# A change to a kernel

A Trainium2 kernel in Tile for eight cores. Each change is traced through the code before it is run; then its result is given, and at the end why.

## The inputs

From the reference program:

~~~python
kernel_name = 'mk_xattn_ffn_d1_seqx_r4_2a7713'
~~~

The reference program's inputs, by name, type and shape, before any split over the cores:

~~~text
x: bfloat16 [2, 1024, 256]
ctx_1024: bfloat16 [2, 64, 256]
L0_xattn_W1: bfloat16 [256, 256]
L0_xattn_b1: bfloat16 [256]
L0_xattn_W2: bfloat16 [256, 256]
L0_xattn_b2: bfloat16 [256]
L0_xattn_gamma: bfloat16 [256]
L0_xattn_beta: bfloat16 [256]
L0_ffn_Wr: bfloat16 [8, 256]
L0_ffn_W1: bfloat16 [8, 1024, 256]
L0_ffn_W2: bfloat16 [8, 256, 512]
~~~

## The kernel

This version passes the check below.

~~~python
from contextlib import ExitStack
from concourse import mybir
from concourse.libnrt import PhysicalAddress, logical_to_physical_core_id
from concourse.kernels.custom_comms.operand import get_peer_info
BF = mybir.dt.bfloat16
F32 = mybir.dt.float32
U32 = mybir.dt.uint32
ACT = mybir.ActivationFunctionType
ALU = mybir.AluOpType
ET = mybir.EngineType
GROUP = [list(range(8))]
NCH = 4
CAP = 128
LIMIT = CAP
def input_shard_spec():
    return {
        "x": (None, ("core_a", "core_b", "hbm"), None),
        "L0_ffn_W1": (("core_a", "core_b", "hbm"), None, None),
        "L0_ffn_W2": (("core_a", "core_b", "hbm"), None, None),
    }
def kernel(tc, ins, outs):
    nc = tc.nc
    V, S, G, T = nc.vector, nc.scalar, nc.gpsimd, nc.tensor
    out = outs[0]
    TT = range(2)
    with ExitStack() as es:
        pool = es.enter_context(tc.sbuf_pool(name="sb", bufs=1))
        wk = es.enter_context(tc.sbuf_pool(name="wk", bufs=2))
        hk = es.enter_context(tc.sbuf_pool(name="hk", bufs=4))
        pp = es.enter_context(tc.psum_pool(name="pp", bufs=8))
        es.enter_context(tc.manual_schedule(engines={ET.PE, ET.DVE, ET.Activation, ET.Pool, ET.SP}))
        def ps(shape, dt=F32):
            return pp.tile(shape, dt, name="ps")
        w1n = pool.tile([128, 8, 256], BF, name="w1n")
        w2n = pool.tile([128, 2, 512], BF, name="w2n")
        x_sb = pool.tile([128, 2, 256], BF, name="x_sb")
        ctx_sb = pool.tile([128, 256], BF, name="ctx_sb")
        w1x = pool.tile([128, 2, 256], BF, name="w1x")
        w2x = pool.tile([128, 2, 256], BF, name="w2x")
        rows = [pool.tile([1, 256], BF, name=f"row{i}") for i in range(4)]
        gb = [pool.tile([128, 256], BF, name=f"gb{i}") for i in range(2)]
        wr_sb = pool.tile([8, 256], BF, name="wr_sb")
        ld = nc.sync.dma_start
        ld(out=x_sb[:], in_=ins["x"].rearrange("t p c -> p t c"))
        nc.scalar.dma_start(out=ctx_sb[:], in_=ins["ctx_1024"].rearrange("b u c -> (b u) c"))
        ld(out=w1n[:], in_=ins["L0_ffn_W1"][0].rearrange("(t p) c -> p t c", p=128))
        ld(out=w2n[:], in_=ins["L0_ffn_W2"][0].rearrange("(t p) f -> p t f", p=128))
        for i, k in enumerate(("gamma", "beta", "b1")):
            ld(out=rows[i][:], in_=ins["L0_xattn_" + k][None, :])
        ld(out=w1x[:], in_=ins["L0_xattn_W1"].rearrange("(t p) c -> p t c", p=128))
        ld(out=rows[3][:], in_=ins["L0_xattn_b2"][None, :])
        ld(out=w2x[:], in_=ins["L0_xattn_W2"].rearrange("(t p) c -> p t c", p=128))
        ones_b = pool.tile([128, 128], BF, name="ones_b")
        V.memset(ones_b[:], 1.0)
        cst = pool.tile([128, 3], F32, name="cst")
        for i, v in enumerate((1.0, -0.5, 0.5)):
            V.memset(cst[:, i:i + 1], v)
        ones_f = pool.tile([128, 128], F32, name="ones_f")
        V.memset(ones_f[:], 1.0)
        warm = pool.tile([128, 1], F32, name="warm")
        S.activation(out=warm[:], in_=cst[:, 0:1], func=ACT.Exp)
        ident = pool.tile([128, 128], BF, name="ident")
        G.affine_select(out=ident[:], in_=ones_b[:], pattern=[[-1, 128]], compare_op=ALU.is_equal, fill=0.0, base=0, channel_multiplier=1)
        tri = pool.tile([128, 128], BF, name="tri")
        G.affine_select(out=tri[:], in_=ones_b[:], pattern=[[1, 128]], compare_op=ALU.is_gt, fill=0.0, base=0, channel_multiplier=-1)
        cum = [pool.tile([128, 128], BF, name=f"cum{t}") for t in TT]
        V.scalar_tensor_tensor(out=cum[0][:], in0=ident[:], scalar=-128.0, in1=tri[:], op0=ALU.mult, op1=ALU.add)
        V.scalar_tensor_tensor(out=cum[1][:], in0=ident[:], scalar=128.0, in1=tri[:], op0=ALU.mult, op1=ALU.subtract)
        G.dma_start(out=wr_sb[:], in_=ins["L0_ffn_Wr"][:, :])
        for i, k in enumerate(("gamma", "beta")):
            G.dma_start(out=gb[i][:], in_=ins["L0_xattn_" + k][None, :].broadcast_to([128, 256]))
        ident_f = pool.tile([128, 128], F32, name="ident_f")
        G.affine_select(out=ident_f[:], in_=ones_f[:], pattern=[[-1, 128]], compare_op=ALU.is_equal, fill=0.0, base=0, channel_multiplier=1)
        iota8 = pool.tile([128, 8], F32, name="iota8")
        G.iota(iota8[:], pattern=[[1, 8]], base=0, channel_multiplier=0, allow_small_or_imprecise_dtypes=True)
        iot = [pool.tile([128, 128], BF, name=f"iot{t}") for t in TT]
        G.iota(iot[0][:], pattern=[[1, 128]], base=-128, channel_multiplier=0, allow_small_or_imprecise_dtypes=True)
        G.iota(iot[1][:], pattern=[[1, 128]], base=1, channel_multiplier=0, allow_small_or_imprecise_dtypes=True)
        D = [dict() for _ in TT]
        def wt(t, key, shape, dt=F32):
            D[t][key] = wk.tile(shape, dt, name=key)
            return D[t][key]
        def bn(t, src, key):
            st = wt(t, key + "st", [128, 6])
            V.bn_stats(out=st[:], in_=src)
        def agg(t, key):
            mv = wt(t, key + "mv", [128, 2])
            V.bn_aggr(out=mv[:], in_=D[t][key + "st"][:])
        def rstd(t, eps, key, dt=F32, power=1):
            ve = wt(t, key + "ve", [128, 1])
            V.tensor_scalar(out=ve[:], in0=D[t][key + "mv"][:, 1:2], scalar1=eps, scalar2=None, op0=ALU.add)
            rs = wt(t, key + "rs", [128, 1], dt)
            G.tensor_tensor(out=rs[:], in0=ve[:], in1=cst[:, power:power + 1], op=ALU.pow)
        def aggr(t, eps, key, *k):
            agg(t, key)
            rstd(t, eps, key, *k)
        mine = [pool.tile([128, 768], BF, name=f"mine{j}") for j in range(NCH)]
        every = [pool.tile([128, 8, 768], BF, name=f"every{j}") for j in range(NCH)]
        own = {}
        cc_es = ExitStack()
        cc1 = cc_es.enter_context(tc.collective(replica_groups=GROUP, shared_outs=[e[:] for e in every], sems=NCH))
        def own_t(j, part):
            if part == 0:
                own[j] = ps([128, 768], BF)
                for ct in range(2):
                    for vg in range(2):
                        o = (ct * 2 + vg) * 128
                        T.transpose(own[j][:, o:o + 128], w1n[:, vg * 4 + j, ct * 128:(ct + 1) * 128], ident[:])
            else:
                for ct in range(2):
                    T.transpose(own[j][:, 512 + ct * 128:512 + (ct + 1) * 128], w2n[:, ct, j * 128:(j + 1) * 128], ident[:])
        def own_send(j):
            cc1.remote_dma_broadcast_einops(every[j][:], mine[j][:], remote_sem=cc1.sems[j], repeat="R p f -> S p R f")
        dm = ps([128, 128])
        def spin(n):
            for _ in range(n):
                T.matmul(dm[:], lhsT=ones_b[:], rhs=ones_b[:], start=True, stop=True)
        x1 = [pool.tile([128, 256], F32, name=f"x1_{t}") for t in TT]
        xb = [pool.tile([128, 256], F32, name=f"xb{t}") for t in TT]
        gbc = pool.tile([128, 2, 2], F32, name="gbc")
        bcol = pool.tile([128, 2], BF, name="bcol")
        b1r = pool.tile([128, 256], BF, name="b1r")
        b2r = pool.tile([128, 256], BF, name="b2r")
        srs = [pool.tile([128, 128], BF, name=f"sr{t}") for t in TT]
        pes = [pool.tile([128, 128], BF, name=f"pe{t}") for t in TT]
        for r in (*pes, b1r, b2r, *srs):
            V.memset(r[:], 0.0)
        gw = pool.tile([128, 2, 8], F32, name="gw")
        wh = pool.tile([128, 2, 2, 8], BF, name="wh")
        xg = [pool.tile([128, 2, 2, CAP], BF, name=f"xg{pr}") for pr in range(4)]
        def attn_y(t):
            d = D[t]
            y = wt(t, "y", [128, 256], BF)
            V.scalar_tensor_tensor(out=y[:], in0=d["va"][:], scalar=d["ri"][:], in1=d["q"][:], op0=ALU.mult, op1=ALU.add)
            p = d["yTp"] = ps([128, 2, 128], BF)
            for ct in range(2):
                T.transpose(p[:, ct, :], y[:, ct * 128:(ct + 1) * 128], ident[:])
            d["yT"] = [wk.tile([128, 128], BF, name=f"yT{ct}") for ct in range(2)]
        def yt(t):
            for ct in range(2):
                S.activation(out=D[t]["yT"][ct][:], in_=D[t]["yTp"][:, ct, :], func=ACT.Copy, scale=gbc[:, 0, ct:ct + 1])
        def attn_h(t):
            d = D[t]
            p = d["hp"] = ps([128, 2, 128])
            for dt in range(2):
                for ct in range(2):
                    T.matmul(p[:, dt, :], lhsT=w1x[:, ct, dt * 128:(dt + 1) * 128], rhs=d["yT"][ct][:], start=(ct == 0 and dt == 0), stop=False, skip_group_check=True)
        def std_row(t):
            d = D[t]
            p = ps([1, 128], BF)
            T.transpose(p[:], d["brs"][:], ident[:])
            d["sr"] = srs[t]
            V.tensor_copy(srs[t][0:1, :], p[:])
        def relu(t):
            d = D[t]
            for dt in range(2):
                T.matmul(d["hp"][:, dt, :], lhsT=b1r[:, dt * 128:(dt + 1) * 128], rhs=d["sr"][:], start=False, stop=True, skip_group_check=True)
            hid = wt(t, "hid", [128, 2, 128], BF)
            S.activation(out=hid[:], in_=d["hp"][:], func=ACT.Relu)
        def z_a(t):
            d = D[t]
            z = d["z"] = ps([128, 256])
            T.matmul(z[:], lhsT=d["sr"][:], rhs=b2r[:], start=True, stop=False)
            for ct in range(2):
                T.matmul(z[:, ct * 128:(ct + 1) * 128], lhsT=d["yT"][ct][:], rhs=ident[:], start=False, stop=False, skip_group_check=True)
        def z_b(t):
            d = D[t]
            for dt in range(2):
                T.matmul(d["z"][:], lhsT=d["hid"][:, dt, :], rhs=w2x[:, dt, :], start=False, stop=(dt == 1))
        def zt_a(t):
            d = D[t]
            zt = d["zT"] = ps([128, 2, 128])
            for ct in range(2):
                T.matmul(zt[:, ct, :], lhsT=b2r[:, ct * 128:(ct + 1) * 128], rhs=d["sr"][:], start=(ct == 0), stop=False, skip_group_check=True)
                T.matmul(zt[:, ct, :], lhsT=ident[:], rhs=d["yT"][ct][:], start=False, stop=False, skip_group_check=True)
        def zt_b(t):
            d = D[t]
            for ct in range(2):
                for dt in range(2):
                    T.matmul(d["zT"][:, ct, :], lhsT=w2x[:, dt, ct * 128:(ct + 1) * 128], rhs=d["hid"][:, dt, :], start=False, stop=(dt == 1), skip_group_check=True)
            zs = wt(t, "zs", [128, 2, 128])
            S.copy(zs[:], d["zT"][:])
        def ve2(t):
            v = wt(t, "ve2", [128, 1])
            V.tensor_scalar(out=v[:], in0=D[t]["bve"][:], scalar1=1e-6, scalar2=None, op0=ALU.mult)
        def stats_z(t):
            d = D[t]
            bn(t, d["z"][:], "c")
            aggr(t, d["ve2"][:], "c")
        def xlogit(t):
            d = D[t]
            p = ps([128, 8])
            n = 0
            for src in (d["xT"], bcol):
                for i in range(2):
                    for ct in range(2):
                        l = src[:, ct, :] if src is not bcol else bcol[:, ct:ct + 1].broadcast_to([128, 128])
                        T.matmul(p[:], lhsT=l, rhs=wh[:, i, ct, :], start=(n == 0), stop=(n == 7))
                        n += 1
            xl = wt(t, "xl", [128, 8])
            S.copy(xl[:], p[:])
        def zlogit(t):
            d = D[t]
            p = d["lgp"] = ps([128, 8])
            for ct in range(2):
                T.matmul(p[:], lhsT=d["zs"][:, ct, :], rhs=gw[:, ct, :], start=(ct == 0), stop=(ct == 1))
        def x1_a(t):
            a = wt(t, "a", [128, 256])
            V.scalar_tensor_tensor(out=a[:], in0=D[t]["z"][:], scalar=D[t]["cmv"][:, 0:1], in1=gb[0][:], op0=ALU.subtract, op1=ALU.mult)
        def x1_b(t):
            d = D[t]
            V.scalar_tensor_tensor(out=x1[t][:], in0=d["a"][:], scalar=d["crs"][:], in1=xb[t][:], op0=ALU.mult, op1=ALU.add)
        def stats_x1(t):
            d = D[t]
            bn(t, x1[t][:], "d")
            aggr(t, 1e-5, "d")
        def norm(t):
            d = D[t]
            nm = wt(t, "nm", [128, 1])
            V.tensor_scalar(out=nm[:], in0=d["dmv"][:, 0:1], scalar1=d["drs"][:], scalar2=-1.0, op0=ALU.mult, op1=ALU.mult)
            xn = wt(t, "xn", [128, 256], BF)
            S.activation(out=xn[:], in_=x1[t][:], func=ACT.Identity, scale=d["drs"][:], bias=nm[:])
        def route(t):
            d = D[t]
            lg = wt(t, "lg", [128, 8])
            V.scalar_tensor_tensor(out=lg[:], in0=d["lgp"][:], scalar=d["crs"][:], in1=d["xl"][:], op0=ALU.mult, op1=ALU.add)
            yield
            m8 = wt(t, "m8", [128, 8])
            V.max(out=m8[:], in_=lg[:])
            yield
            mk = wt(t, "mk", [128, 9], BF)
            V.tensor_scalar(out=mk[:, 0:8], in0=lg[:], scalar1=m8[:, 1:2], scalar2=None, op0=ALU.is_ge)
            p = ps([128, 8])
            T.matmul(p[:], lhsT=cum[t][:], rhs=mk[:, 0:8], start=True, stop=True)
            yield
            pb = wt(t, "pb", [128, 8])
            V.tensor_copy(pb[:], p[:])
            d["sh"] = [wk.tile([128, 2, CAP], BF, name=f"sh{pr}") for pr in range(4)]
            yield
        def onehot(t, e, eng=V):
            eng.tensor_scalar(out=D[t]["sh"][e // 2][:, e % 2, :], in0=iot[t][:], scalar1=D[t]["pb"][:, e:e + 1], scalar2=None, op0=ALU.is_equal)
        def gather(pr):
            p = ps([128, 2, 2, CAP])
            e = pr * 2
            for ct in range(2):
                for t in TT:
                    T.matmul(p[:, ct, :, :], lhsT=D[t]["xn"][:, ct * 128:(ct + 1) * 128], rhs=D[t]["sh"][pr][:], start=(t == 0 and ct == 0), stop=(t == 1), skip_group_check=True)
            S.copy(xg[pr][:], p[:])
        xp = []
        spin(18)
        for t in TT:
            p = ps([128, 2, 128], BF)
            xp.append(p)
            for ct in range(2):
                T.transpose(p[:, ct, :], x_sb[:, t, ct * 128:(ct + 1) * 128], ident[:])
            wt(t, "xT", [128, 2, 128], BF)
        spin(6)
        ks = pool.tile([128, 1], F32, name="ks")
        kj = pool.tile([128, 256], BF, name="kj")
        S.activation(out=kj[:], in_=ctx_sb[:], func=ACT.Copy, scale=1.0 / 256, accum_out=ks[:])
        S.copy(D[0]["xT"][:], xp[0][:])
        S.copy(D[1]["xT"][:], xp[1][:])
        bn(0, x_sb[:, 0, :], "a")
        bn(1, x_sb[:, 1, :], "a")
        aggr(0, 1e-5, "a")
        kc = pool.tile([128, 256], BF, name="kc")
        V.tensor_scalar(out=kc[:], in0=ctx_sb[:], scalar1=ks[:], scalar2=None, op0=ALU.subtract)
        kp = ps([128, 2, 128], BF)
        for ct in range(2):
            T.transpose(kp[:, ct, :], kc[:, ct * 128:(ct + 1) * 128], ident[:])
        spin(4)
        aggr(1, 1e-5, "a")
        kct = pool.tile([128, 2, 128], BF, name="kct")
        V.tensor_scalar(out=kct[:], in0=kp[:], scalar1=1.0 / 16, scalar2=None, op0=ALU.mult)
        ws = [pool.tile([8, 1], F32, name=f"ws{i}") for i in range(2)]
        wj = pool.tile([8, 256], BF, name="wj")
        wc = [pool.tile([8, 256], F32, name=f"wc{i}") for i in range(2)]
        wg = pool.tile([8, 256], F32, name="wg")
        S.activation(out=wj[:], in_=wr_sb[:], func=ACT.Copy, scale=1.0 / 256, accum_out=ws[0][:])
        G.tensor_scalar(out=wc[0][:], in0=wr_sb[:], scalar1=ws[0][:], scalar2=None, op0=ALU.subtract)
        G.tensor_tensor(out=wg[:], in0=wc[0][:], in1=gb[0][0:8, :], op=ALU.mult)
        for t in TT:
            p = D[t]["sc"] = ps([128, 64])
            for ct in range(2):
                T.matmul(p[:], lhsT=D[t]["xT"][:, ct, :], rhs=kct[:, ct, t * 64:(t + 1) * 64], start=(ct == 0), stop=(ct == 1))
        own_t(0, 0)
        spin(8)
        own_t(0, 1)
        for t in TT:
            mx = wt(t, "mx", [128, 1])
            V.reduce_max(mx[:], D[t]["sc"][:], axis=mybir.AxisListType.X)
        for t in TT:
            d = D[t]
            nb = wt(t, "nb", [128, 1])
            V.tensor_scalar(out=nb[:], in0=d["mx"][:], scalar1=d["ars"][:], scalar2=-1.0, op0=ALU.mult, op1=ALU.mult)
            pe = pes[t]
            sm = wt(t, "sm", [128, 1])
            S.activation(out=pe[:, t * 64:(t + 1) * 64], in_=d["sc"][:], func=ACT.Exp, bias=nb[:], scale=d["ars"][:], accum_out=sm[:])
            wt(t, "pT", [128, 128], BF)
            d["pTp"] = ps([128, 128], BF)
            T.transpose(d["pTp"][:], pe[:], ident[:])
            d["va"] = ps([128, 256])
        def qn(t):
            q = wt(t, "q", [128, 256])
            V.tensor_scalar(out=q[:], in0=x_sb[:, t, :], scalar1=D[t]["amv"][:, 0:1], scalar2=D[t]["ars"][:], op0=ALU.subtract, op1=ALU.mult)
        qn(0)
        qn(1)
        for t in TT:
            ri = wt(t, "ri", [128, 1])
            V.reciprocal(ri[:], D[t]["sm"][:])
            V.tensor_copy(D[t]["pT"][:], D[t]["pTp"][:])
        S.copy(mine[0][:], own[0][:])
        for t in TT:
            T.matmul(D[t]["va"][:], lhsT=D[t]["pT"][:], rhs=kc[:], start=True, stop=True)
        gp = ps([128, 2, 2])
        for i in range(2):
            for ct in range(2):
                T.matmul(gp[:, i, ct:ct + 1], lhsT=rows[i][:, ct * 128:(ct + 1) * 128], rhs=ones_b[0:1, 0:1], start=True, stop=True)
        G.tensor_tensor(out=xb[0][:], in0=x_sb[:, 0, :], in1=gb[1][:], op=ALU.add)
        own_send(0)
        S.activation(out=wj[:], in_=wg[:], func=ACT.Copy, scale=1.0 / 256, accum_out=ws[1][:])
        attn_y(0)
        V.tensor_copy(gbc[:], gp[:])
        V.tensor_copy(bcol[:], gp[:, 1, :])
        own_t(1, 0)
        attn_y(1)
        bn(0, D[0]["y"][:], "b")
        bn(1, D[1]["y"][:], "b")
        agg(0, "b")
        agg(1, "b")
        G.tensor_tensor(out=b2r[0:1, :], in0=rows[1][:], in1=rows[3][:], op=ALU.add)
        G.tensor_scalar(out=wc[1][:], in0=wg[:], scalar1=ws[1][:], scalar2=None, op0=ALU.subtract)
        rstd(0, 1e-6, "b", BF, 2)
        rstd(1, 1e-6, "b", BF, 2)
        yt(0)
        yt(1)
        own_t(1, 1)
        S.copy(mine[1][:], own[1][:])
        p = ps([1, 256])
        T.matmul(p[:], lhsT=ones_b[0:1, 0:1], rhs=rows[2][:], start=True, stop=False)
        for ct in range(2):
            T.matmul(p[:], lhsT=bcol[:, ct:ct + 1], rhs=w1x[:, ct, :], start=False, stop=(ct == 1))
        attn_h(0)
        S.copy(b1r[0:1, :], p[:])
        attn_h(1)
        spin(2)
        std_row(0)
        p = ps([128, 2, 2, 8])
        for i in range(2):
            for ct in range(2):
                T.transpose(p[:, i, ct, :], wc[i][:, ct * 128:(ct + 1) * 128], ident_f[0:8, 0:8])
        std_row(1)
        G.tensor_tensor(out=xb[1][:], in0=x_sb[:, 1, :], in1=gb[1][:], op=ALU.add)
        own_send(1)
        relu(0)
        z_a(0)
        relu(1)
        V.tensor_copy(gw[:], p[:, 1, :, :])
        V.tensor_copy(wh[:, 0, :, :], p[:, 0, :, :])
        V.tensor_tensor(out=wh[:, 1, :, :], in0=p[:, 0, :, :], in1=wh[:, 0, :, :], op=ALU.subtract)
        z_a(1)
        z_b(0)
        zt_a(0)
        z_b(1)
        ve2(0)
        ve2(1)
        stats_z(0)
        x1_a(0)
        stats_z(1)
        zt_b(0)
        zt_a(1)
        zt_b(1)
        xlogit(0)
        xlogit(1)
        own_t(2, 0)
        zlogit(0)
        own_t(2, 1)
        zlogit(1)
        S.activation(out=warm[:], in_=cst[:, 0:1], func=ACT.Silu)
        S.copy(mine[2][:], own[2][:])
        own_t(3, 0)
        own_t(3, 1)
        S.copy(mine[3][:], own[3][:])
        spin(10)
        r0, r1 = route(0), route(1)
        x1_b(0)
        next(r0)
        x1_a(1)
        next(r0)
        bn(0, x1[0][:], "d")
        next(r0)
        x1_b(1)
        agg(0, "d")
        next(r1)
        bn(1, x1[1][:], "d")
        rstd(0, 1e-5, "d")
        next(r1)
        agg(1, "d")
        spin(6)
        next(r0)
        rstd(1, 1e-5, "d")
        own_send(2)
        next(r1)
        spin(10)
        onehot(0, 0)
        onehot(0, 1)
        norm(0)
        next(r1)
        onehot(1, 0)
        onehot(1, 1)
        xn = wt(1, "xn", [128, 256], BF)
        V.tensor_scalar(out=xn[:], in0=x1[1][:], scalar1=D[1]["dmv"][:, 0:1], scalar2=D[1]["drs"][:], op0=ALU.subtract, op1=ALU.mult)
        own_send(3)
        for t in TT:
            for e in (6, 7):
                onehot(t, e, G)
        for e in (2, 4):
            for t in TT:
                for i in range(2):
                    onehot(t, e + i)
        for j in range(NCH):
            cc1.wait_inc(cc1.sems[j], 16, acquire=[every[j][:]])
        cc_es.close()
        gs = pool.tile([128, 8], F32, name="gs")
        shT = [pool.tile([128, 2, 2, 128], BF, name=f"shT{pr}") for pr in range(4)]
        wms = []
        def gates():
            for t in TT:
                d = D[t]
                dl = wt(t, "dl", [128, 1])
                V.tensor_tensor(out=dl[:], in0=d["m8"][:, 1:2], in1=d["m8"][:, 0:1], op=ALU.subtract)
                V.tensor_scalar(out=dl[:], in0=dl[:], scalar1=d["drs"][:], scalar2=0.5, op0=ALU.mult, op1=ALU.mult)
            yield
            for t in TT:
                th = wt(t, "th", [128, 1])
                S.activation(out=th[:], in_=D[t]["dl"][:], func=ACT.Tanh)
            yield
            for t in TT:
                d = D[t]
                w1 = wt(t, "w1", [128, 1])
                V.tensor_scalar(out=w1[:], in0=d["th"][:], scalar1=0.5, scalar2=0.5, op0=ALU.mult, op1=ALU.add)
                k0 = wt(t, "k0", [128, 8])
                V.tensor_scalar(out=k0[:], in0=d["lg"][:], scalar1=d["m8"][:, 0:1], scalar2=d["th"][:], op0=ALU.is_ge, op1=ALU.mult)
            yield
            for t in TT:
                d = D[t]
                wm = wt(t, "wm", [128, 8], BF)
                V.tensor_scalar(out=d["mk"][:, 8:9], in0=d["m8"][:, 2:3], scalar1=d["m8"][:, 1:2], scalar2=256.0, op0=ALU.is_ge, op1=ALU.mult)
                V.scalar_tensor_tensor(out=wm[:], in0=d["mk"][:, 0:8], scalar=d["w1"][:], in1=d["k0"][:], op0=ALU.mult, op1=ALU.subtract)
            yield
            p = ps([128, 9])
            for t in TT:
                T.matmul(p[:], lhsT=ones_b[:], rhs=D[t]["mk"][:], start=(t == 0), stop=(t == 1))
            V.reduce_max(most[:], p[:], axis=mybir.AxisListType.X)
            V.tensor_copy(most_i[:], most[0:1, :])
            yield
            slot_gates()
            yield
            over.append(nc.values_load(most_i[:], engines=[ET.PE, ET.DVE, ET.Activation], min_val=0, max_val=65536))
            yield
        most = pool.tile([128, 1], F32, name="most")
        most_i = pool.tile([1, 1], mybir.dt.int32, name="most_i")
        over = []
        def dense():
            xT = pool.tile([128, 2, 256], BF, name="xnT")
            wd = [pool.tile([128, 8], F32, name=f"wd{t}") for t in TT]
            for t in TT:
                V.memset(acc[t][:], 0.0)
            for t in TT:
                d = D[t]
                p = ps([128, 2, 128], BF)
                for ct in range(2):
                    T.transpose(p[:, ct, :], d["xn"][:, ct * 128:(ct + 1) * 128], ident[:])
                V.tensor_copy(xT[:, :, t * 128:(t + 1) * 128], p[:])
                i8 = pool.tile([128, 8], U32, name=f"i8{t}")
                V.max_index(out=i8[:], in_max=d["m8"][:], in_values=d["lg"][:])
                i8f = pool.tile([128, 2], F32, name=f"i8f{t}")
                V.tensor_copy(i8f[:], i8[:, 0:2])
                w0 = pool.tile([128, 1], F32, name=f"w0{t}")
                V.tensor_scalar(out=w0[:], in0=d["th"][:], scalar1=-0.5, scalar2=0.5, op0=ALU.mult, op1=ALU.add)
                wa = pool.tile([128, 8], F32, name=f"wa{t}")
                V.tensor_scalar(out=wa[:], in0=iota8[:], scalar1=i8f[:, 0:1], scalar2=w0[:], op0=ALU.is_equal, op1=ALU.mult)
                V.tensor_scalar(out=wd[t][:], in0=iota8[:], scalar1=i8f[:, 1:2], scalar2=d["w1"][:], op0=ALU.is_equal, op1=ALU.mult)
                V.tensor_tensor(out=wd[t][:], in0=wd[t][:], in1=wa[:], op=ALU.add)
            hs = {}
            def up(e, j):
                h = ps([128, 2, 256])
                for vg in (1, 0):
                    for ct in range(2):
                        o = (ct * 2 + vg) * 128
                        T.matmul(h[:, vg, :], lhsT=every[j][:, e, o:o + 128], rhs=xT[:, ct, :], start=(ct == 0), stop=(ct == 1))
                sg = hk.tile([128, 256], BF, name="sgd")
                S.activation(out=sg[:], in_=h[:, 1, :], func=ACT.Silu)
                hs[e, j] = hk.tile([128, 256], BF, name="acd")
                V.tensor_tensor(out=hs[e, j][:], in0=h[:, 0, :], in1=sg[:], op=ALU.mult)
            def down(e, j):
                if j == 0:
                    hs[e] = ps([128, 2, 256])
                for t in TT:
                    T.matmul(hs[e][:, t, :], lhsT=hs[e, j][:, t * 128:(t + 1) * 128], rhs=every[j][:, e, 512:768], start=(j == 0 and t == 0), stop=(j == NCH - 1), skip_group_check=True)
                if j == NCH - 1:
                    for t in TT:
                        V.scalar_tensor_tensor(out=x1[t][:], in0=hs[e][:, t, :], scalar=wd[t][:, e:e + 1], in1=x1[t][:], op0=ALU.mult, op1=ALU.add)
            ej = [(e, j) for e in range(8) for j in range(NCH)]
            for k in range(len(ej) + 2):
                if k < len(ej):
                    up(*ej[k])
                if k >= 2:
                    down(*ej[k - 2])
        def slot_gates():
            p = ps([128, 8])
            for e in range(8):
                for t in TT:
                    T.matmul(p[:, e:e + 1], lhsT=D[t]["sh"][e // 2][:, e % 2, :], rhs=D[t]["wm"][:, e:e + 1], start=(t == 0), stop=(t == 1))
            V.tensor_copy(gs[:], p[:])
        def slot_transpose(pr):
            p = ps([128, 2, 2, 128], BF)
            for t in TT:
                for i in range(2):
                    T.transpose(p[:, t, i, :], D[t]["sh"][pr][:, i, :], ident[:])
            V.tensor_copy(shT[pr][:], p[:])
        yb = [ps([128, 2, 256]) for _ in range(3)]
        yp = [yb[e // 2][:, e % 2, :] for e in range(6)] + [ps([128, 256])[:] for _ in range(2)]
        steps = [(j, pr) for j in range(NCH) for pr in range(4)]
        acts = {}
        def first(k):
            j, pr = steps[k]
            ev = every[j]
            h = ps([128, 2, 2, CAP])
            for vg in (1, 0):
                for i in range(2):
                    for ct in range(2):
                        o = (ct * 2 + vg) * 128
                        T.matmul(h[:, vg, i, :], lhsT=ev[:, pr * 2 + i, o:o + 128], rhs=xg[pr][:, ct, i, :], start=(ct == 0), stop=(ct == 1))
            sg = hk.tile([128, 2, CAP], BF, name="sg")
            S.activation(out=sg[:], in_=h[:, 1, :, :], func=ACT.Silu)
            ac = acts[k] = hk.tile([128, 2, CAP], BF, name="ac")
            V.tensor_tensor(out=ac[:], in0=h[:, 0, :, :], in1=sg[:], op=ALU.mult)
        def second(k):
            j, pr = steps[k]
            for i in range(2):
                T.matmul(yp[pr * 2 + i], lhsT=acts[k][:, i, :], rhs=every[j][:, pr * 2 + i, 512:768], start=(j == 0 and (i == 0 or pr == 3)), stop=(j == NCH - 1), skip_group_check=True)
        acc = None
        ys = [pool.tile([128, 256], BF, name=f"ys{e}") for e in range(8)]
        def combine(pr):
            es2 = (2 * pr, 2 * pr + 1)
            for e in es2:
                if pr == 2 or e == 7:
                    V.tensor_scalar(out=ys[e][:], in0=yp[e], scalar1=gs[:, e:e + 1], scalar2=None, op0=ALU.mult)
                else:
                    S.activation(out=ys[e][:], in_=yp[e], func=ACT.Copy, scale=gs[:, e:e + 1])
        def scatter(pr, t):
            for e in (2 * pr, 2 * pr + 1):
                T.matmul(acc[t][:], lhsT=shT[pr][:, t, e % 2, :], rhs=ys[e][:], start=(e == 0), stop=(e == 7), skip_group_check=True)
        n = len(steps)
        g = gates()
        slot_transpose(0)
        gather(0)
        gather(1)
        slot_transpose(1)
        for k in range(n + 2):
            if k < n:
                first(k)
            if k < 2:
                gather(k + 2)
            if k >= 2:
                second(k - 2)
            if k > 1:
                next(g, None)
            if k in (9, 10):
                slot_transpose(k - 7)
            if k == n:
                acc = [ps([128, 256]) for _ in TT]
            if k >= n - 2:
                combine(k - (n - 2))
                if k == n:
                    scatter(0, 0)
        for pr in range(1, 4):
            scatter(pr, 0)
        for pr in range(4):
            scatter(pr, 1)
        with tc.If(over[0] > LIMIT, preferred_fallthrough_block=False):
            dense()
        o_sb = [pool.tile([128, 256], BF, name=f"o{t}") for t in TT]
        o_in = [pool.tile([128, 8, 256], BF, name=f"oin{t}") for t in TT]
        ov = out.rearrange("t (r p) c -> p t r c", p=128)
        def at(arm, r):
            k = logical_to_physical_core_id(arm.logical - arm.logical % 8 + r, arm.node_id_4, trn_type="TRN2")
            return PhysicalAddress.from_phys(k, node_id=arm.node_id_4)
        def total(t):
            V.tensor_tensor(out=o_sb[t][:], in0=acc[t][:], in1=x1[t][:], op=ALU.add)
        with tc.collective(replica_groups=GROUP, shared_outs=[o[:] for o in o_in], sems=2) as cc:
            for arm in tc.SwitchCoreId([ET.Pool, ET.SP, ET.DVE], n=256):
                r = arm.logical % 8
                to = get_peer_info(arm.pa, at(arm, 0))
                n_in = sum(get_peer_info(at(arm, q), at(arm, 0)).peer_dma_mask.bit_count() for q in range(1, 8))
                if not r:
                    cc.wait_entry_barrier(synchronizes=[o[:] for o in o_in])
                for t in TT:
                    total(t)
                    if r:
                        cc.remote_dma(o_in[t][:, r, :], o_sb[t][:], remote_sem=cc.sems[t], pid=to.peer_pid, routing_id=to.peer_routing_id, dma_engine_mask=to.peer_dma_mask)
                    else:
                        nc.sync.dma_start(out=ov[:, t, 0, :], in_=o_sb[t][:])
                if not r:
                    for t in TT:
                        cc.wait_inc(cc.sems[t], n_in, acquire=[o_in[t][:]])
                        nc.sync.dma_start(out=ov[:, t, 1:8, :], in_=o_in[t][:, 1:8, :])
~~~

## The check

Each version is built for the chip and then run in the instruction-level simulator with its race detector on. The run must end, and the outputs must be finite and agree with the reference within bounds. A version can fail by a data race, a semaphore race, a deadlock, NaN or inf, wrong values, a read of memory that it has not written, or a refusal by the build. The simulator fills memory that was never written with NaN and refuses most reads of bytes that still belong to an earlier tile. Tile gives a tile its slot at its first write; tiles of one tag take their slots in the order in which the code first writes them, while other ready work may be reordered; a deadlock over slots is found when the kernel is built.

## Change 1, to the kernel above

~~~diff
--- before.py
+++ after.py
@@ -270,8 +270,9 @@
             T.transpose(kp[:, ct, :], kc[:, ct * 128:(ct + 1) * 128], ident[:])
         spin(4)
         aggr(1, 1e-5, "a")
-        kct = pool.tile([128, 2, 128], BF, name="kct")
-        V.tensor_scalar(out=kct[:], in0=kp[:], scalar1=1.0 / 16, scalar2=None, op0=ALU.mult)
+        kct = [pool.tile([128, 2, 64], BF, name=f"kct{t}") for t in TT]
+        for t in TT:
+            V.tensor_scalar(out=kct[t][:], in0=kp[:, :, t * 64:(t + 1) * 64], scalar1=1.0 / 16, scalar2=None, op0=ALU.mult)
         ws = [pool.tile([8, 1], F32, name=f"ws{i}") for i in range(2)]
         wj = pool.tile([8, 256], BF, name="wj")
         wc = [pool.tile([8, 256], F32, name=f"wc{i}") for i in range(2)]
@@ -282,7 +283,7 @@
         for t in TT:
             p = D[t]["sc"] = ps([128, 64])
             for ct in range(2):
-                T.matmul(p[:], lhsT=D[t]["xT"][:, ct, :], rhs=kct[:, ct, t * 64:(t + 1) * 64], start=(ct == 0), stop=(ct == 1))
+                T.matmul(p[:], lhsT=D[t]["xT"][:, ct, :], rhs=kct[t][:, ct, :], start=(ct == 0), stop=(ct == 1))
         own_t(0, 0)
         spin(8)
         own_t(0, 1)
@@ -451,21 +452,24 @@
             p = ps([128, 9])
             for t in TT:
                 T.matmul(p[:], lhsT=ones_b[:], rhs=D[t]["mk"][:], start=(t == 0), stop=(t == 1))
-            V.reduce_max(most[:], p[:], axis=mybir.AxisListType.X)
-            V.tensor_copy(most_i[:], most[0:1, :])
+            V.tensor_scalar(out=cnt[:, 0:8], in0=p[:, 0:8], scalar1=p[:, 8:9], scalar2=None, op0=ALU.add)
+            V.reduce_max(cnt[:, 8:9], cnt[:, 0:8], axis=mybir.AxisListType.X)
+            V.tensor_copy(cnt_i[:], cnt[0:1, :])
+            V.tensor_scalar(out=fits[:], in0=cnt[:, 0:8], scalar1=float(LIMIT), scalar2=None, op0=ALU.is_le)
             yield
             slot_gates()
             yield
-            over.append(nc.values_load(most_i[:], engines=[ET.PE, ET.DVE, ET.Activation], min_val=0, max_val=65536))
-            yield
-        most = pool.tile([128, 1], F32, name="most")
-        most_i = pool.tile([1, 1], mybir.dt.int32, name="most_i")
+            over.append(tokens(8))
+            yield
+        cnt = pool.tile([128, 9], F32, name="cnt")
+        cnt_i = pool.tile([1, 9], mybir.dt.int32, name="cnt_i")
+        fits = pool.tile([128, 8], F32, name="fits")
         over = []
+        def tokens(e):
+            return nc.values_load(cnt_i[0:1, e:e + 1], engines=[ET.PE, ET.DVE, ET.Activation], min_val=0, max_val=131072)
         def dense():
             xT = pool.tile([128, 2, 256], BF, name="xnT")
             wd = [pool.tile([128, 8], F32, name=f"wd{t}") for t in TT]
-            for t in TT:
-                V.memset(acc[t][:], 0.0)
             for t in TT:
                 d = D[t]
                 p = ps([128, 2, 128], BF)
@@ -501,18 +505,20 @@
                 if j == NCH - 1:
                     for t in TT:
                         V.scalar_tensor_tensor(out=x1[t][:], in0=hs[e][:, t, :], scalar=wd[t][:, e:e + 1], in1=x1[t][:], op0=ALU.mult, op1=ALU.add)
-            ej = [(e, j) for e in range(8) for j in range(NCH)]
-            for k in range(len(ej) + 2):
-                if k < len(ej):
-                    up(*ej[k])
-                if k >= 2:
-                    down(*ej[k - 2])
+            for e in range(8):
+                ne = tokens(e)
+                with tc.If(ne > LIMIT, preferred_fallthrough_block=False):
+                    for j in range(NCH + 2):
+                        if j < NCH:
+                            up(e, j)
+                        if j >= 2:
+                            down(e, j - 2)
         def slot_gates():
             p = ps([128, 8])
             for e in range(8):
                 for t in TT:
                     T.matmul(p[:, e:e + 1], lhsT=D[t]["sh"][e // 2][:, e % 2, :], rhs=D[t]["wm"][:, e:e + 1], start=(t == 0), stop=(t == 1))
-            V.tensor_copy(gs[:], p[:])
+            V.tensor_tensor(out=gs[:], in0=p[:], in1=fits[:], op=ALU.mult)
         def slot_transpose(pr):
             p = ps([128, 2, 2, 128], BF)
             for t in TT:
~~~

### Trace

1. The hunks in order.
 - Hunk 1: `kct` [128,2,128] becomes two tiles [128,2,64], filled by two VectorE reads of the PSUM tile `kp`.
 - Hunk 2: the score matmul takes `kct[t][:, ct, :]` as its moving operand.
 - Hunk 3: `most`/`most_i` become `cnt` [128,9], `cnt_i` [1,9] and `fits` [128,8]; the step holds four VectorE instructions; `tokens(e)` loads one column into registers; `dense` loses the memset of `acc`.
 - Hunk 4: the flat 32-entry pipeline becomes eight nested `tc.If` blocks, each with its own 6-trip pipeline.
 - Hunk 5: `slot_gates` multiplies the PSUM gates by `fits`.

2. `kct` bytes. `kp` is [128,2,128] with ct in the middle. For t=0 the read is `kp[:, :, 0:64]`, two runs of 64 bf16; for t=1 it starts at element 64, byte 128. Both starts are element-aligned, which is what the Trainium skill's SBUF page asks of an operand; the narrow-write rule concerns PSUM writes, and this write goes to SBUF. The matmul for t formerly read `kct[:, ct, t*64:(t+1)*64]`, exactly the elements now at `kct[t][:, ct, :]`. Output [128,64] matches `sc`. The two tiles have distinct names and the old one's total size.

3. Who reads the removed names? `most` and `most_i` occurred in the `gates` step, in the load and in their definitions; all are replaced. `cnt`, `cnt_i`, `fits` and `tokens` are bound after `def gates` but before `g = gates()` and the first `next(g, None)` at k=2, so the closures resolve.

4. The counting step, run at k=6. `p` [128,9] is the ones-matmul over `mk`, so every partition holds the eight counts and the tie sum. `mk[:, 8:9]` was written at k=5 and `mk[:, 0:8]` in `route`, so all nine columns exist.
 - `cnt[:, 0:8] = p[:, 0:8] + p[:, 8:9]`: two PSUM operands. Is that the forbidden pair? The PSUM page says that a VectorE instruction with two PSUM tensor inputs reads the second as zeros, but that pointer scalars do not count; `p[:, 8:9]` is a [128,1] scalar. Legal.
 - `reduce_max` reads columns 0..7 and writes column 8 of the same tile: no overlap.
 - `cnt_i` copies row 0, all nine columns written, fp32 to int32 on whole values.
 - `fits` reads columns 0..7.
 These are dependent VectorE instructions back to back. The drain alone would not make them safe, but the accesses go through tiles whose read-after-write dependencies are tracked, and `manual_schedule` fixes order without removing those waits, as the chained in-place `dl` instructions in the same generator need too.

5. Range. One expert's count is at most 256. The tie sum is at most 256 tokens × 256.0 = 65536. The sum is at most 65792, under `max_val=131072`. Every value is exact in fp32, and 256 is exact in bf16.

6. `fits` before use. `slot_gates` runs at k=7, after the k=6 write in VectorE program order. Its `tensor_tensor` has `p` in PSUM and `fits` in SBUF, one PSUM tensor input, and writes the SBUF tile `gs`. `combine` first reads `gs` at k=14. Closed by that order and the tracked dependency.

7. Meaning of the split. Say expert 3 has 140 tokens, with no tie.
 - `fits[:,3]` = 0, so `gs[:,3]` = 0 and `ys[3] = yp[3]*0`. Can that be NaN? Tile 0 fills slots upward from 0 (iota −128..−1 against rank−128), tile 1 downward from 127 (iota 1..128 against 128−rank), so 140 tokens make some slots sum two rows. Those are finite, hence ys[3] is 0.
 - The other experts have at most 128 tokens and no collision; they go through `scatter` into `acc`.
 - `over[0]` is column 8, 140 > 128, so `dense` runs; only `ne = tokens(3)` exceeds 128, and `x1` gains expert 3 weighted by `wd[:,3]`.
 - `total` adds `acc` and `x1`: each expert once. So the removed memset must indeed go, since `acc` now holds wanted sums.
 With a tie every cnt is at least 256: all `gs` are 0, `acc` is 0, and all eight dense branches run, with weights from `max_index`. With no overflow `fits` is 1 everywhere and the result is unchanged.

8. `acc` across the block. It is fully written by the scatters (start at e=0, stop at e=7) before the If, and read after it. `dense` no longer touches it, so two PSUM slots stay occupied and six remain.

9. Slots inside a nested If, e=0. Trips: j=0 up; 1 up; 2 up and down(0); 3 up and down(1); 4 down(2); 5 down(3). `hs[e]` is first written at j=2 and its last readers are the two VectorE adds at j=5, in the same block. Each `h` is released after its multiply. So `hs[e]` plus a few `h` tiles share six slots. `acd` holds at most three of its four buffers (j, j−1, j−2); `sgd` is read at once. Does a cycle arise between experts? Expert e+1's `h` waits only on readers issued earlier, so no wait points forward in program order.

10. Dictionary keys and accumulation. `hs[e,j]` is written in `up(e,j)` before `down(e,j)`. In `down`, `start` holds only for j=0, t=0: one clear of the bank, then t=1 overwrites cleared columns. The whole tile [128,2,256] fp32 is 2 KiB, one bank.

11. Control flow. The bodies use TensorE, ScalarE and VectorE only; `tokens` loads registers on exactly `ET.PE, ET.DVE, ET.Activation`, the set of the outer condition, so every engine with work in a nested block holds the value. The eight loads read `cnt_i`, which stays resident with bufs=1. Are register counts a danger? Each `ne` serves only its own If and is dead afterwards; nesting is two deep. An untaken branch leaves tile accesses unexecuted, a situation that the outer If already poses for the same `x1`, `hk` and PSUM tiles; how the builder balances nested blocks is not printed, so nothing can be held against it.

12. The `tokens(8)` load at k=8 comes two steps after its writer; PE, VectorE and ScalarE wait only for earlier VectorE work. No cycle.

13. Weighing. No certain fault was found. The riskiest new access is the nested If with its register loads and PSUM tiles; it closes on `hs[e]` and every `h` being written and read inside one block, and on the loads naming all three engines that work there. The value split closes on `in1=fits[:]` paired with `ne > LIMIT` at the same threshold. The forecast is a pass, with the leftover doubt on nested conditionals in the build.

Verdict before the run: it passes the check (chance of passing: 83 in 100).

### Result

The version deadlocked.

~~~text
concourse.bass_interp.DeadlockException: Deadlock detected!
Tile ps_1023 (needed by I-1019, BassTileConditionalBlock from kernel.py::588) is waiting for a slot of tag 'ps' (without tag= or offset=, a tile's tag is its name) of pool 'pp' (bufs=8); only 2 of that tag's slots are held (by ps_995, ps_996), but this control-flow block can't start until as many are free as its body uses.
If the tiles on a line above must be live at the same time, raise bufs= for their tag or give some of them another tag.
Core 0, ins I-1537, BassTileSwitchBlock from kernel.py::599 deadlocked waiting for instruction I-1229, InstTensorScalarPtr from kernel.py::507 to complete in instruction I-1537
Core 0, ins I-1537, BassTileSwitchBlock from kernel.py::599 deadlocked waiting for instruction I-1410, InstTensorScalarPtr from kernel.py::507 to complete in instruction I-1537
Core 0,
~~~

## Trying a fix

The message says that the conditional block from line 588 cannot start: tag `ps` of pool `pp` has 8 slots, `ps_995` and `ps_996` hold 2, and the block wants more than the other 6. Line 599, eleven lines below, is the `SwitchCoreId` loop, so 588 is the outer `tc.If(over[0] > LIMIT`. The two held tiles are `acc`, written by `scatter` before the block and read by `total` after it. Change 1 removed `V.memset(acc[t][:], 0.0)`, the only use of `acc` in `dense`. Likely that use made the body leave those two slots alone; without it the rotating `p`, `h` and `hs` tiles spread over all eight. The message's tail is cut. A repair can end `acc` before the block. Adding it to `x1` there keeps the sum and also clears the nested blocks.

~~~diff
--- before.py
+++ after.py
@@ -586,4 +586,6 @@
         for pr in range(4):
             scatter(pr, 1)
+        for t in TT:
+            V.tensor_tensor(out=x1[t][:], in0=acc[t][:], in1=x1[t][:], op=ALU.add)
         with tc.If(over[0] > LIMIT, preferred_fallthrough_block=False):
             dense()
@@ -595,5 +597,5 @@
             return PhysicalAddress.from_phys(k, node_id=arm.node_id_4)
         def total(t):
-            V.tensor_tensor(out=o_sb[t][:], in0=acc[t][:], in1=x1[t][:], op=ALU.add)
+            V.tensor_copy(o_sb[t][:], x1[t][:])
         with tc.collective(replica_groups=GROUP, shared_outs=[o[:] for o in o_in], sems=2) as cc:
             for arm in tc.SwitchCoreId([ET.Pool, ET.SP, ET.DVE], n=256):
~~~

The last reader of `acc` now stands before the block, so no `ps` tile is live across it and all eight slots can be free at its start. `dense` adds the overflowing experts to an fp32 `x1` that already holds the scattered sum; `total` only rounds it to bf16. Only the order of the fp32 additions changes on the dense path. The remaining risk is that nested blocks ask for more slots than one pool has, or hide another build fault. Chance of passing: 85 in 100.

The patched version passed the check.

The run confirms that ending `acc` before the outer `tc.If` removes the deadlock, so the body, nested blocks included, fits in eight slots. It does not show why the body wanted more than six: the role given to the removed memset stays a likelihood. The patch cures the fault for the check and was not run on a chip. It keeps the whole change and moves only the add of `acc`.

## Why change 1 failed

The deciding rule comes from the message: a control-flow block whose body does not touch the tiles then holding slots, as here, starts only when as many slots are free as its body uses, and a tile that is read after the block cannot free its slot first. So the body's demand has to fit beside every tile that is live across the block and that the body does not use.

Before the change `dense` was one flat body that itself wrote `acc`, and it passed with the same two slots held. Change 1 altered both things: it removed that write and put `up` and `down` into eight inner `tc.If` bodies. No run separates the two. How the scheduler counts is not printed. The two runs show only that the body of change 1 needs more than six slots of tag `ps` and at most eight.

The add into `x1` makes the last read of `acc` precede the block. The wait of the block for that read is no cycle, since the scatters and the add need nothing from the block.

On a chip. The build stops while the instructions are being ordered, so no program exists and nothing reaches a chip.

The trace in hindsight. Step 9 went wrong: "So `hs[e]` plus a few `h` tiles share six slots", closed by "no wait points forward in program order". It assumed that slots are taken one by one as instructions reach them. By the message this block starts only when as many slots are free as its body uses, so the lack of a forward wait inside the body does not show that the block can start.

Step 8 had the right figure, "six remain", and saw that `dense` no longer touches `acc`, but no step weighed the demand of the entire outer body against that figure. Step 11 then likened the nested blocks to the single outer If and set the builder's handling aside. The printed lines showed the difference: `V.memset(acc[t][:], 0.0)` left `dense` while `acc` stayed live across. They could have raised the alarm, though not fixed the exact demand. Step 13 repeats the error: that `hs[e]` and every `h` are written and read inside one block says nothing of how many slots the block needs before it starts. Step 1 lists five hunks where the diff has four, since the change to `slot_gates` stands in the fourth, which does no harm. The patched version keeps the count, the split by `fits` and the nested blocks, and it passed, so the check found no second fault in them.

To carry over. When allocating code stands in a control-flow block, count for each tag the slots that the block's whole body needs, nested bodies included, against those left by the tiles that are live across the block and that the body does not use. Count again when the body is restructured or when its use of a tile that is live across the block changes.
